# A change to a kernel

A Trainium2 kernel in raw Bass. Each change is traced through the code before it is run; then its result is given, and at the end why.

## The inputs

From the reference program:

~~~python
kernel_name = 'mk_adaln_d1_jaxref_r4_f7cf9a'
~~~

The reference program's inputs, by name, type and shape:

~~~text
L0_attn_x: float32 [4, 1024, 512]
L0_attn_ln1_g: float32 [512]
L0_attn_ln1_b: float32 [512]
L0_attn_ln2_g: float32 [512]
L0_attn_ln2_b: float32 [512]
L0_attn_tm_w: float32 [512]
L0_attn_tm_u: float32 [512]
L0_attn_tm_mu_r: float32 [512]
L0_attn_tm_mu_k: float32 [512]
L0_attn_tm_mu_v: float32 [512]
L0_attn_tm_Wr: float32 [512, 512]
L0_attn_tm_Wk: float32 [512, 512]
L0_attn_tm_Wv: float32 [512, 512]
L0_attn_tm_Wout: float32 [512, 512]
L0_attn_cm_mu_r: float32 [512]
L0_attn_cm_mu_k: float32 [512]
L0_attn_cm_Wr: float32 [512, 512]
L0_attn_cm_Wk: float32 [512, 512]
L0_attn_cm_Wv: float32 [512, 512]
L0_ffn_Wr: float32 [8, 512]
L0_ffn_Wg: float32 [8, 352, 512]
L0_ffn_Wu: float32 [8, 352, 512]
L0_ffn_Wd: float32 [8, 512, 352]
L0_ffn_Wsg: float32 [704, 512]
L0_ffn_Wsu: float32 [704, 512]
L0_ffn_Wsd: float32 [512, 704]
L0_c: float32 [4, 512]
L0_wmod: float32 [512, 3072]
~~~

## The kernel

This version passes the check below. Parts that the changes do not touch are left out, as marked.

~~~python
import math
from contextlib import ExitStack
import concourse.bass as bass
from concourse import mybir
ALU = mybir.AluOpType
ACT = mybir.ActivationFunctionType
AX = mybir.AxisListType
F32 = mybir.dt.float32
F32R = mybir.dt.float32r
I32 = mybir.dt.int32
P = 128
D = 512
C = D // P
B, T = 4, 1024
N = B * T
NT = N // P
TPB = T // P
EPS = 1e-5
E = 8
F = 352
FK = -(-F // P)
# ... lines 22 to 29 left out
SPLIT = 19
LAG = 4
# ... lines 32 to 40 left out
LN_1E8 = 18.420680743952367
# ... lines 42 to 46 left out
        self.sem = sem
        self.at = {name: i + 1 for i, name in enumerate(names)}
# ... lines 49 to 56 left out
    def __init__(self, pair, offset, count, first=0):
        self.pair, self.offset, self.count, self.first = pair, offset, count, first
# ... lines 59 to 67 left out
    def only(self, n):
        return self.pair is None and self.n == n
# ... lines 70 to 77 left out
ROUTED0 = 2 * SPLIT
# ... lines 79 to 150 left out
class Shelf:
    def __init__(self, nc, at):
        self.nc, self.at = nc, at
    def put(self, name, shape, dt=F32):
# ... lines 155 to 162 stand in the diff
    with eng.Fori(0, (high - low) // 2) as k:
        for j in range(2):
            body(Tile(k, low + j, NT))
    for t in range(high, JOIN):
        body(Tile(None, t, NT))
# ... lines 168 to 189 left out
def in_turn(*stages):
    def body(t):
        for stage_of, lag in stages:
            s = t.back(lag)
            if s.real():
                stage_of(s)
    lags = [lag for _, lag in stages]
    return max(0, -min(lags)), max(0, max(lags)), body
# ... lines 198 to 207 left out
        for stage_of, lag in stages:
# ... lines 209 to 212 left out
def build(nc, io, out):
    x_d = io["x"].rearrange("b t d -> (b t) d")
    out_d = out.rearrange("b t d -> (b t) d")
    def scratch(name, shape, dt=F32):
        return nc.dram_tensor(name, shape, dt).ap()
    mod_d = scratch("mod_rows", [B, 6 * D])
# ... lines 219 to 221 left out
    h3_d = scratch("h3_rows", [N, D])
# ... lines 223 to 226 left out
    with ctx:
        def sem(name):
            return ctx.enter_context(nc.semaphore(name))
# ... lines 230 to 233 left out
        def flat(ap):
            return ap.rearrange("p a b -> p (a b)")
        psum = [ctx.enter_context(nc.psum_tensor(f"bank{i}", [P, D], F32)) for i in range(8)]
# ... lines 237 to 254 left out
        vecs = consts.put("vecs", [P, 9, C])
# ... lines 256 to 259 left out
        G1, B1, G2, B2, MUR, MUK, MUV, MUR2, MUK2 = range(9)
        logits = consts.put("logits", [P, NT, 8])
        wrt = consts.put("wrt", [P, C, 8])
        wrt_hl = consts.put("wrt_hl", [P, C, 16], F32R)
        wrt_hi, wrt_lo = wrt_hl[:, :, 0:8], wrt_hl[:, :, 8:16]
# ... lines 265 to 280 stand in the diff
        mod1 = first.put("mod1", [P, B, 2, D])
        h_t = first.put("h_t", [P, 2, D])
        hh = first.put("hh", [P, 2, D])
# ... lines 284 to 290 stand in the diff
        z_t = stage[1][:, 0:D]
        sk_t = stage[1][:, D:2 * D]
        vk_t = stage[1][:, 2 * D:3 * D]
        rw_t = stage[1][:, 3 * D:4 * D]
# ... lines 295 to 300 stand in the diff
        zero_rows = first.put("zero_rows", [P, D])
# ... lines 302 to 305 left out
        mv1h = first.put("mv1h", [P, 2, 2])
# ... lines 307 to 315 stand in the diff
        for i in range(2):
            gu_hi.append(second.put(f"gu{i}_hi", [P, C, GU], F32R))
            gu_in.append(Shelf(nc, second.at).put(f"gu{i}_in", [P, C, GU]))
            gu_lo.append(second.put(f"gu{i}_lo", [P, C, GU], F32R))
# ... lines 320 to 332 left out
        second.at = max(second.at, w1_at + 8 * 4 * C * D + 4 * (2 * D + D + 8 * D))
# ... lines 334 to 345 left out
        sc_rows = second.put("sc_rows", [P, 2, D])
# ... lines 347 to 390 left out
        base = fourth.put("base", [P, NT, D])
# ... lines 392 to 402 left out
        steps_below = temp.put("steps_below", [P, NJ, E])
# ... lines 404 to 411 stand in the diff
        cb_out = raw[1][:, 0:4 * D].rearrange(by_pair, s=2, a=2)
        vec_in = sem("vec_in")
# ... lines 414 to 420 stand in the diff
        gb_in = sem("gb_in")
        x_in = pair_of_sems("x_in")
# ... lines 423 to 443 left out
        sc_out = pair_of_sems("sc_out")
        sc_last_in = pair_of_sems("sc_last_in")
        sc_last_out = sem("sc_last_out")
# ... lines 447 to 453 left out
        const_pool = sem("const_pool")
# ... lines 455 to 460 stand in the diff
        wsplit_lo = sem("wsplit_lo")
        lnx_vec = steps("lnx_vec", "stats", "moments")
        lnx_pool = steps("lnx_pool", "var", "rstd")
        lnh_vec = steps("lnh_vec", "scaled", "h", "stats", "moments")
# ... lines 465 to 512 left out
        route_vec = sem("route_vec")
# ... lines 514 to 530 left out
        SHARED_SPLITS = [("gu", 0), ("dn", 0), ("gu", 1), ("dn", 1)]
        SHARED_HI_STEP, SHARED_LO_STEP = [0, 2, 3, 4], [0, 3, 4, 5]
        def shared_split(part, i):
            return sh_split_lo, SHARED_SPLITS.index((part, i)) + 1
        def shared_halves(part, i):
            if part == "gu":
                return flat(gu_in[i][:]), flat(gu_hi[i][:]), flat(gu_lo[i][:])
# ... lines 538 to 546 stand in the diff
                pe.matmul(acc, act_hi[i], w_hi[i], start=(i == 0), stop=False)
                pe.matmul(acc, act_hi[i], w_lo[i], start=False, stop=False)
                last = pe.matmul(acc, act_lo[i], w_hi[i], start=False, stop=(i == chunks - 1))
            return last
        def chunks_of(ap, n=C):
            return [ap[:, c, :] for c in range(n)]
        def turn(pe, bank, rows):
            for c in range(C):
                last = pe.transpose(bank[:, c * P:(c + 1) * P], rows[:, c * P:(c + 1) * P], ident[:])
# ... lines 556 to 566 left out
        PS_LG = psum[3][:, F:F + 16]
        PS_RANK = psum[3][:, F + 16:F + 16 + (GT + 1) * E].rearrange("p (t e) -> p t e", e=E)
        def mod_t_ready(t):
            batch = t.n // TPB
            return mod_t_in[batch % 2], 16 * (batch // 2) + 16
# ... lines 572 to 580 stand in the diff
        PAD_ROWS_AT = len(GROUPS) * ROUTE_OPS + 3
        SHIFTS_AT = PAD_ROWS_AT + 35
# ... lines 583 to 593 left out
        def wait_a2(eng):
            eng.wait_ge(*lg_vec.done(NT - 1, "copied"))
            for p in range(2):
                eng.wait_ge(xres_out[p], 16 * (NT // 2))
                eng.wait_ge(h3_out[p], 16 * (NT // 2))
        def wait_routed(eng):
            for p in range(2):
                eng.wait_ge(ys_out[p], 16 * len(range(p, NU, 2)))
        PS_X, PS_G, PS_U, PS_H, PS_RT, PS_Y = psum[0], psum[1:3], psum[3:5], psum[5], psum[6], psum[7]
# ... lines 603 to 649 stand in the diff
                row = sp.snap(t.n * P) if t.pair is not None else t.n * P
                if t.back(2).real():
                    sp.wait_ge(*lnh_vec.done(t.back(2).n, "scaled"))
                sp.dma_start(x_t[:, t.p, :], x_d[bass.ds(row, P), :]).then_inc(x_in[t.p], 16)
# ... lines 654 to 662 left out
            def load_hin(t):
# ... lines 664 to 678 left out
            def first_x2(t):
# ... lines 680 to 683 left out
            def load_shared_gu(i):
                sp.dma_start(flat(gu_in[i][:]), io["sh_gu"][i]).then_inc(sw_in[i], 16)
            def shared_gate_up(t):
                if t.only(NT) or t.only(NT + 1):
# ... lines 688 to 694 stand in the diff
                sp.dma_start(dn_in[i][:, 0:whole, :],
                             io["sh_dn"][i][0:whole * P, :].rearrange("(k p) d -> p k d", p=P)).then_inc(sw_in[2 + i], 16)
                sp.dma_start(dn_in[i][0:F - whole * P, whole, :],
                             io["sh_dn"][i][whole * P:F, :]).then_inc(sw_in[2 + i], 16)
            def load_gb(batch):
                sp.dma_start(gb_t[:], mod_d[batch, 5 * D:6 * D].partition_broadcast(P)).then_inc(gb_in, 16)
# ... lines 701 to 752 left out
                sp.wait_ge(*base_vec.done(tile, "base"))
                sp.dma_start(xres_d[row:row + P, :], rs_t[:]).then_inc(rs_out, 16)
            def load_scattered(n):
                if n == 0:
                    sp.wait_ge(route_ones, 2)
                    sp.wait_ge(route_const, 4)
                if n >= 2:
                    sp.wait_ge(sc_out[n % 2], 32 * (n // 2))
                sp.wait_ge(h3_out[n % 2], 16 * (n // 2) + 16)
                sp.dma_start(sc_rows[:, n % 2, :], h3_d[n * P:(n + 1) * P, :]).then_inc(sc_in[n % 2], 16)
# ... lines 763 to 765 left out
            lead, _, channel_step = in_turn((load_mod, 0), (load_x2r, 0), (load_xr, 0), (load_shared, 0), (load_rs, LAG),
# ... lines 767 to 773 left out
            def time_step_and_gate_up(t):
                time_step(t)
# ... lines 776 to 782 stand in the diff
            for b in EARLY_BATCHES:
# ... lines 784 to 790 left out
            def load_gu(j):
                if j >= 2:
                    sp.wait_ge(*rw_lo_vec.done(j - 2, "gu_lo"))
                if j >= NJ:
                    load_raw_gu(sp, j % 2, io["sh_gu"][j - NJ])
                    return
                column = table_column(j)
                expert_of[j] = sp.value_load(eid[0:1, column:column + 1], min_val=0, max_val=E - 1)
                load_raw_gu(sp, j % 2, io["ex_gu"][bass.ds(expert_of[j], 1)].rearrange("a p c -> (a p) c"))
            def load_dn(j):
                if j >= 2:
                    sp.wait_ge(*rw_lo_vec.done(j - 2, "dn_lo"))
                if j >= NJ:
                    load_raw_dn(sp, j % 2, io["sh_dn"][j - NJ])
                else:
                    load_raw_dn(sp, j % 2, io["ex_dn"][bass.ds(expert_of[j], 1)].rearrange("a f d -> (a f) d"))
            def pad_rows(e):
                if e >= 2:
                    sp.wait_ge(pad_out[e % 2], 16 * (e // 2))
# ... lines 810 to 818 stand in the diff
            sp.wait_ge(*base_vec.done(FU - 1, "base"))
            sp.dma_start(xres_d[(FU - 1) * P:FU * P, :], rs_t[:]).then_inc(rs_out, 16)
            sp.wait_ge(pads_zero, 1)
# ... lines 822 to 841 stand in the diff
                first = sp.value_load(row_of_tile[0:1, column:column + 1], min_val=0,
                                      max_val=XS_ROWS - (P if is_single(j) else R))
                if k >= 2:
                    sp.wait_ge(*x_pe.done(k - 2, "turned"))
                sp.dma_start(ex_x[:, k % 2, :], xs_d[bass.ds(first + half * P, P), :]).then_inc(ex_in[k % 2], 16)
# ... lines 847 to 856 stand in the diff
                    sp.wait_ge(fb_in[n % 2], 16 * (n // 2))
                sp.dma_start(base[:, n, :], xres_d[n * P:(n + 1) * P, :]).then_inc(fb_in[n % 2], 16)
# ... lines 859 to 879 left out
            for n in range(2 * COMBINED_FIRST, NT):
                sp.wait_ge(*base_vec.done(n, "base"))
                sp.dma_start(out_d[n * P:(n + 1) * P, :], base[:, n, :]).then_inc(tail_out, 16)
# ... lines 883 to 886 left out
        def _(pool):
# ... lines 888 to 893 stand in the diff
            pool.memset(h1T[:, 1, :, P:P + 1], 0.0).then_inc(const_ready, 1)
            pool.wait_ge(const_pool, 2)
            pool.affine_select(out=ident[:], in_=ident[:], compare_op=ALU.not_equal, fill=1.0, base=0,
                               pattern=[[-1, P]], channel_multiplier=1).then_inc(const_ready, 1)
            pool.tensor_scalar(keep[:], keep_i[:], 0.0, None, ALU.is_gt).then_inc(const_ready, 1)
# ... lines 899 to 941 left out
            def scatter(n):
                pool.wait_ge(route_vec, (group_of(n) + 1) * ROUTE_OPS)
                pool.wait_ge(sc_in[n % 2], 16 * (n // 2) + 16)
                for k in range(2):
                    pool.indirect_dma_start(xs_d, bass.IndirectOffsetOnAxis(ap=slots[:, k, n:n + 1], axis=0),
                                            sc_rows[:, n % 2, :], None).then_inc(sc_out[n % 2], 16)
# ... lines 948 to 990 left out
            pool.iota(first_row_i[:, NPAIR:NJ, :], [[P, NSINGLE], [0, E]], base=0,
                      channel_multiplier=0).then_inc(table_const_i, 1)
            pool.wait_ge(table_const_i, 2)
# ... lines 994 to 1006 stand in the diff
            wait_routed(pool)
            for pair in range(NT // 2):
                for k, (rows, arrived) in enumerate(((cb_y1, y1_in), (cb_y2, y2_in))):
                    if pair >= 2:
                        pool.wait_ge(*(cb_vec.done(pair - 2, "both") if k else cb_act.done(pair - 2, "first")))
                    for a in range(2):
                        n = 2 * pair + a
                        pool.indirect_dma_start(rows[:, pair % 2, a, :], None, ys_d,
                                                bass.IndirectOffsetOnAxis(ap=out_slots[:, k, n:n + 1], axis=0)
# ... lines 1016 to 1030 stand in the diff
                    act.wait_ge(*mix_vec.done(t.back(1).n, "first_col"))
                for c in range(C):
                    last = act.activation(h1T[:, t.p, c, 1:P + 1], PS_T1[:, c * P:(c + 1) * P], ACT.Identity,
                                          bias=vecs[:, B1, c:c + 1], scale=vecs[:, G1, c:c + 1])
                last.then_inc(h1T_act.sem, 1)
            def mix_hi(t):
# ... lines 1037 to 1041 left out
            def sr(t):
# ... lines 1043 to 1046 left out
            def sk(t):
# ... lines 1048 to 1059 stand in the diff
                    act.wait_ge(*mix2_vec.done(t.back(1).n, "first_col"))
                for c in range(C):
                    last = act.activation(h2T[:, t.p, c, 1:P + 1], PS_T23[:, c * P:(c + 1) * P], ACT.Identity,
                                          bias=vecs[:, B2, c:c + 1], scale=vecs[:, G2, c:c + 1])
                last.then_inc(h2T_act.sem, 1)
# ... lines 1065 to 1176 left out
            def routed_x_hi(k):
                if k >= 2:
                    act.wait_ge(*u_pe.done(ROUTED0 + k - 2, "up"))
                else:
                    act.wait_ge(*u_pe.done(max(u for u in UNIT if UNIT[u].early and UNIT[u].x_slot == k), "up"))
                act.wait_ge(*x_pe.done(k, "turned"))
                act.activation(flat(ex_x_hi[k % 2]), PS_X[:], ACT.Copy).then_inc(x_act.sem, 1)
# ... lines 1184 to 1197 left out
                act.dma_start(ys_d[first:first + P, :], y_rows[:, k % 2, :]).then_inc(ys_out[k % 2], 16)
# ... lines 1199 to 1212 stand in the diff
                unit = UNIT[u]
# ... lines 1214 to 1226 left out
            def first_product(q):
# ... lines 1228 to 1236 left out
                for a in range(2):
                    n = 2 * q + a
                    last = act.activation(cb_out[:, p, a, :], cb_y1[:, p, a, :], ACT.Copy, scale=w1[:, n, :])
# ... lines 1240 to 1253 left out
                    store_y(NU - 2 + unit.half)
# ... lines 1255 to 1308 stand in the diff
            def x_moments(t):
                bridge(dve, 0, lnx_vec.done(t.n, "stats"))
# ... lines 1311 to 1316 stand in the diff
                                         ALU.mult).then_inc(lnh_vec.sem, 1)
            def h_of(t):
# ... lines 1319 to 1326 stand in the diff
                                         mod1[:, bass.ds(batch, 1), 0, :].rearrange("p a d -> p (a d)"), ALU.mult,
                                         ALU.add).then_inc(lnh_vec.sem, 1)
            def h_stats(t):
                dve.wait_ge(*lnh_vec.done(t.n, "h"))
                dve.bn_stats(st1h[:, t.p, :], h_t[:, t.p, :]).then_inc(lnh_vec.sem, 1)
            def h_moments(t):
                bridge(dve, 1, lnh_vec.done(t.n, "stats"))
                dve.bn_aggr(mv1h[:, t.p, :], st1h[:, t.p, :]).then_inc(lnh_vec.sem, 1)
            def hhat(t):
# ... lines 1336 to 1340 left out
            def first_col(t):
# ... lines 1342 to 1345 left out
            def mixes(t):
# ... lines 1347 to 1349 left out
                for m, mu in enumerate((MUR, MUK, MUV)):
                    for c in range(C):
                        last = dve.scalar_tensor_tensor(mix1[:, m, c, :], diff1[:, c, :], vecs[:, mu, c:c + 1],
                                                        h1T[:, t.p, c, 0:P], ALU.mult, ALU.add)
                last.then_inc(mix_vec.sem, 1)
            def mix_lo(t):
# ... lines 1356 to 1359 left out
            def z_of(t):
# ... lines 1361 to 1363 left out
                dve.tensor_tensor(z_t, PS_K[:], u_bc[:], ALU.add).then_inc(post_vec.sem, 1)
            def vk_of(t):
                dve.wait_ge(*rkv_pe.done(t.n, "v"))
                if t.back(1).real():
                    dve.wait_ge(*rw_pool.done(t.back(1).n, "rw"))
# ... lines 1369 to 1374 stand in the diff
            def x2_of(t):
# ... lines 1376 to 1386 stand in the diff
            def moments_2(t):
# ... lines 1388 to 1500 left out
                    dve.wait_ge(*base_vec.done(tile - 1, "base"))
# ... lines 1502 to 1699 left out
            def x_lo(k):
                dve.wait_ge(*x_act.done(k, "hi"))
                dve.tensor_tensor(flat(ex_x_lo[k % 2]), PS_X[:], flat(ex_x_hi[k % 2]).bitcast(F32),
                                  ALU.subtract).then_inc(x_vec.sem, 1)
# ... lines 1704 to 1709 left out
            def y_of_unit(k):
                if k >= 2:
                    dve.wait_ge(ys_out[k % 2], 16 * (k // 2))
                dve.wait_ge(*u_pe.done(ROUTED0 + k, "down"))
                dve.tensor_copy(y_rows[:, k % 2, :], PS_Y[:]).then_inc(y_row_vec.sem, 1)
# ... lines 1715 to 1722 stand in the diff
                hid_of(u)
                pieces(BEHIND_HID, u)
                if not unit.half:
                    if unit.n == FU:
# ... lines 1727 to 1732 stand in the diff
                if unit.k + 1 < NU:
                    x_lo(unit.k + 1)
# ... lines 1735 to 1744 left out
            def weighted(q):
# ... lines 1746 to 1748 left out
                for a in range(2):
                    last = dve.scalar_tensor_tensor(cb_out[:, p, a, :], cb_y2[:, p, a, :], w2[:, 2 * q + a, :],
# ... lines 1751 to 1792 left out
            hidlo_rows(UNITS - 1)
# ... lines 1794 to 1809 stand in the diff
                pe.wait_ge(*hh_vec.done(t.n, "hhat"))
                turn(pe, PS_T1, hh[:, t.p, :]).then_inc(t1_pe.sem, 1)
            def mixed_product(t, m, w, bank):
                return product(pe, bank[:], chunks_of(xm_hi[:, t.p, m]), chunks_of(xm_lo[:, t.p, m]),
                               chunks_of(hi[w]), chunks_of(lo[w]))
# ... lines 1815 to 1831 stand in the diff
                    pe.wait_ge(*rw_vec.done(t.back(1).n, "rw_lo"))
                pe.wait_ge(*rw_pool.done(t.n, "rw"))
                turn(pe, PS_TR, rw_t).then_inc(rw_pe.sem, 1)
# ... lines 1835 to 1844 stand in the diff
                    pe.wait_ge(*h2T_act.done(t.back(1).n, "h2T"))
# ... lines 1846 to 1852 left out
            def r2(t):
                if t.back(1).real():
# ... lines 1855 to 1860 stand in the diff
            def k2(t):
# ... lines 1862 to 1866 left out
                        chunks_of(lo["k2"])).then_inc(rk2_pe.sem, 1)
# ... lines 1868 to 1879 left out
                        chunks_of(lo["v2"])).then_inc(tk_pe.sem, 1)
# ... lines 1881 to 2033 left out
            def turn_rows(k):
                if k:
                    pe.wait_ge(*x_vec.done(k - 1, "lo"))
                pe.wait_ge(ex_in[k % 2], 16 * (k // 2) + 16)
                turn(pe, PS_X, ex_x[:, k % 2, :]).then_inc(x_pe.sem, 1)
# ... lines 2039 to 2048 stand in the diff
                if u == EARLY0 + 1:
# ... lines 2050 to 2077 left out
    io = {name: nc.dram_tensor("in_" + name, v.shape, mybir.dt.from_np(v.dtype), kind="ExternalInput").ap()
          for name, v in arrays.items()}
# ... lines 2080 to 2083 left out
~~~

## The check

Each version is built for the chip and then run in the instruction-level simulator with its race detector on. The run must end, and the outputs must be finite and agree with the reference within bounds. A version can fail by a data race, a semaphore race, a deadlock, NaN or inf, wrong values, a read of memory that it has not written, or a refusal by the build. The simulator fills memory that was never written with NaN and refuses most reads of bytes that still belong to an earlier tile.

## Change 1, to the kernel above

~~~diff
--- before.py
+++ after.py
@@ -155,8 +155,8 @@
         tensor = self.nc.alloc_sbuf_tensor_at(name, shape, dt, offset=self.at)
         self.at += -(-4 * math.prod(shape[1:]) // 32) * 32
         return tensor
-def time_mix(eng, lead, lag, body):
-    low = lag + 2 + lag % 2
+def time_mix(eng, lead, lag, body, low=None):
+    low = low or lag + 2 + lag % 2
     high = min(NT - lead, JOIN) // 2 * 2
     for t in range(-lead, low):
         body(Tile(None, t, NT))
@@ -265,16 +265,20 @@
         bridge_col = consts.put("bridge_col", [P, 4])
         W1 = ["r", "k", "v", "o"]
         W2 = ["r2", "k2", "v2"]
-        hi, lo = {}, {}
+        hi, lo, weight_in = {}, {}, {}
         w2_at = consts.at
         wmod = Shelf(nc, w2_at).put("wmod", [P, C, 6 * D])
         w2_shelf = Shelf(nc, w2_at)
         for w in W2:
-            hi[w], lo[w] = w2_shelf.put(f"w_{w}_hi", [P, C, D], F32R), w2_shelf.put(f"w_{w}_lo", [P, C, D], F32R)
+            hi[w] = w2_shelf.put(f"w_{w}_hi", [P, C, D], F32R)
+            weight_in[w] = Shelf(nc, w2_shelf.at).put(f"w_{w}_in", [P, C, D])
+            lo[w] = w2_shelf.put(f"w_{w}_lo", [P, C, D], F32R)
         w1_at = w2_shelf.at
         w1_shelf = Shelf(nc, w1_at)
         for w in W1:
-            hi[w], lo[w] = w1_shelf.put(f"w_{w}_hi", [P, C, D], F32R), w1_shelf.put(f"w_{w}_lo", [P, C, D], F32R)
+            hi[w] = w1_shelf.put(f"w_{w}_hi", [P, C, D], F32R)
+            weight_in[w] = Shelf(nc, w1_shelf.at).put(f"w_{w}_in", [P, C, D])
+            lo[w] = w1_shelf.put(f"w_{w}_lo", [P, C, D], F32R)
         first = w1_shelf
         x_t = first.put("x_t", [P, 2, D])
         xh = first.put("xh", [P, D])
@@ -284,7 +288,6 @@
         diff1 = first.put("diff1", [P, C, P])
         h1T = first.put("h1T", [P, 2, C, P + 1])
         xm_hi = first.put("xm_hi", [P, 2, 3, C, P], F32R)
-        last_stage = Shelf(nc, first.at).put("last_stage", [P, C * D])
         xm_lo = first.put("xm_lo", [P, 2, 3, C, P], F32R)
         stage = [first.put(f"stage{i}", [P, C * D]) for i in range(2)]
         mix1 = stage[0][:, 0:3 * D].rearrange("p (m c t) -> p m c t", m=3, c=C)
@@ -295,6 +298,8 @@
         sr_more = first.put("sr_more", [P, D])
         sr_t = [stage[0][:, 3 * D:4 * D], sr_more[:]]
         u_bc = first.put("u_bc", [P, D])
+        mod_home = Shelf(nc, first.at)
+        sa_rows, ca_rows = mod_home.put("sa_rows", [P, D]), mod_home.put("ca_rows", [P, D])
         rw_hi = first.put("rw_hi", [P, C, P], F32R)
         rw_lo = first.put("rw_lo", [P, C, P], F32R)
         hin_t = first.put("hin_t", [P, 2, D])
@@ -307,9 +312,13 @@
         rstd1h = first.put("rstd1h", [P, 2, 1])
         var1 = first.put("var1", [P, 2])
         cT = first.put("cT", [P, C, B])
+        ga_rows = first.put("ga_rows", [P, D])
         assert first.at <= nc.sbuf_usable_end
-        mod_rows = [ring[0:B, p, :] for ring in (h_t, hh, hin_t) for p in range(2)]
-        gate_sign, gate_neg = xh[0:B, :], flat(diff1[0:B, :, :])
+        ones_row = sr_more[0:1, 0:P]
+        SA, CA, GA, SB, CB, GB = range(6)
+        mod_rows = {SA: sa_rows[0:B, :], CA: ca_rows[0:B, :], GA: ga_rows[0:B, :], SB: hin_t[0:B, 0, :],
+                    CB: hin_t[0:B, 1, :], GB: ca_rows[0:B, :]}
+        gate_size = xh[0:B, :]
         second = Shelf(nc, w1_at)
         gu_hi, gu_lo, dn_hi, dn_lo = [], [], [], []
         gu_in, dn_in = [], []
@@ -404,8 +413,9 @@
         eid_f = temp.put("eid_f", [P, NJ, 1])
         row_f = temp.put("row_f", [P, NJ, 1])
         assert temp.at <= w2_at + 4 * (2 * RAW - D)
+        LAST_HOME = {24: 7, 25: 8, 26: 0, 27: 1, 28: 2, 29: 3, 30: 5, 31: 6}
         def last_rows(n):
-            return base[:, n - 26, :] if n < 30 else sc_rows[:, n % 2, :]
+            return base[:, LAST_HOME[n], :]
         by_pair = "p (s a d) -> p s a d"
         cb_y1 = raw[0][:, 0:4 * D].rearrange(by_pair, s=2, a=2)
         cb_y2 = raw[0][:, 4 * D:8 * D].rearrange(by_pair, s=2, a=2)
@@ -414,7 +424,7 @@
         c_in = sem("c_in")
         wmod_in = [sem(f"wmod_in{q}") for q in range(3)]
         u_in = sem("u_in")
-        w_in = [sem(f"w_in{i}") for i in range(3)]
+        w_in = [sem(f"w_in{i}") for i in range(len(W1))]
         mod_out = sem("mod_out")
         mod1_in = sem("mod1_in")
         mod_t_in = pair_of_sems("mod_t_in")
@@ -455,6 +465,7 @@
         const_ready = sem("const_ready")
         silu_c = sem("silu_c")
         mod_mm = sem("mod_mm")
+        mod_act = sem("mod_act")
         mod_vec = sem("mod_vec")
         u_ready = sem("u_ready")
         wsplit_hi = sem("wsplit_hi")
@@ -538,9 +549,10 @@
             return flat(dn_in[i][:]), flat(dn_hi[i][:]), flat(dn_lo[i][:])
         ORDER = W1 + W2
         NW = len(ORDER)
-        staged = [stage[i % 2][:] for i in range(NW - 1)]
-        staged.append(last_stage[:])
-        staged_in = [(w_in[i % 2], 16 * (i // 2) + 16) for i in range(NW - 1)] + [(w_in[2], 16)]
+        def weight_arrived(w):
+            return w_in[ORDER.index(w) % len(W1)], 16 * (ORDER.index(w) // len(W1)) + 16
+        def split_at(w):
+            return ORDER.index(w) + 1
         def product(pe, acc, act_hi, act_lo, w_hi, w_lo):
             chunks = len(act_hi)
             for i in range(chunks):
@@ -572,9 +584,16 @@
         def wait_h_rows(eng):
             for p in range(2):
                 eng.wait_ge(h_out[p], 16 * (NT // 2))
-        MOD_AT = [1, 2, 7, 8, 9, 14]
-        MOD_DONE = MOD_AT[-1]
-        CONSTS = 5
+        GATE_OPS = 4
+        MOD_BANK = {SA: psum[0], CA: psum[1], GA: psum[3], SB: psum[4], CB: psum[5], GB: psum[7]}
+        MOD_TURN = {SA: 1, CA: 2, GA: 5, SB: 6, CB: 7, GB: 8}
+        SPREAD_TURN = {SA: 3, CA: 4}
+        MOD_COPIED = {SA: 1, CA: 2, SB: 5, CB: 6}
+        SPREAD = psum[6:8]
+        SPLIT_IN_STEP = {-4: ["r", "k"], -2: ["v"], 0: ["o"], 5: ["r2"], 8: ["k2"], 11: ["v2"]}
+        GATE_IN_STEP = {1: GA, 2: GB}
+        SPLITS_DONE = 12
+        CONSTS = 6
         ROUTE_OPS = 25
         ROUTE_LESS_MAX, ROUTE_HOT, ROUTE_RANK = 2, 17, 19
         EARLY_BATCHES = range(FU // TPB, (SPLIT - 1) // TPB + 1)
@@ -603,47 +622,49 @@
         block = ctx.enter_context(nc.Block())
         @block.sync
         def _(sp):
-            names = ["ln1_g", "ln1_b", "ln2_g", "ln2_b", "mu_r", "mu_k", "mu_v", "mu_r2", "mu_k2"]
             def load_wmod(q):
                 for c in range(C):
                     sp.dma_start(wmod[:, c, 2 * q * D:2 * (q + 1) * D],
                                  io["wmod"][c * P:(c + 1) * P, 2 * q * D:2 * (q + 1) * D]).then_inc(wmod_in[q], 16)
-            def load_weight(i):
-                if 2 <= i < NW - 1:
-                    sp.wait_ge(wsplit_lo, i - 1)
-                sp.dma_start(staged[i].rearrange("p (c n) -> p c n", c=C),
-                             io["w_" + ORDER[i]].rearrange("(c p) n -> p c n", p=P)).then_inc(staged_in[i][0], 16)
-            def store_mod(m):
-                sp.wait_ge(mod_vec, MOD_AT[m])
-                sp.dma_start(mod_d[:, m * D:(m + 1) * D], mod_rows[m]).then_inc(mod_out, 16)
+            def load_weight(w):
+                sp.dma_start(weight_in[w][:], io["w_" + w].rearrange("(c p) n -> p c n", p=P)).then_inc(w_in[ORDER.index(w) % len(W1)], 16)
+            def store_mod(m, stored):
+                sp.dma_start(mod_d[:, m * D:(m + 1) * D], mod_rows[m]).then_inc(stored, 16)
             sp.dma_start(cT[:], io["cT"].rearrange("(c p) b -> p c b", p=P)).then_inc(c_in, 16)
+            sp.dma_start(x_t[:, 0, :], x_d[0:P, :]).then_inc(x_in[0], 16)
             load_wmod(0)
-            load_weight(0)
-            load_weight(1)
+            load_weight("r")
+            load_weight("k")
+            sp.dma_start(x_t[:, 1, :], x_d[P:2 * P, :]).then_inc(x_in[1], 16)
             load_wmod(1)
+            load_weight("v")
             load_wmod(2)
-            for t in range(2):
-                sp.dma_start(x_t[:, t, :], x_d[t * P:(t + 1) * P, :]).then_inc(x_in[t], 16)
-            store_mod(0)
-            store_mod(1)
-            for i in range(2, len(W1)):
-                load_weight(i)
-            sp.wait_ge(mod_out, 32)
-            for b in range(B):
-                sp.dma_start(flat(mod1[:, b]), mod_d[b, 0:2 * D].partition_broadcast(P)).then_inc(mod1_in, 16)
-            for m in range(2, 6):
-                store_mod(m)
-            for i in range(len(W1), NW - 1):
-                load_weight(i)
+            load_weight("o")
+            sp.dma_start(u_bc[:], io["u"].partition_broadcast(P)).then_inc(u_in, 16)
+            for m in (SA, CA):
+                sp.wait_ge(mod_act, MOD_COPIED[m])
+                store_mod(m, mod_out)
             sp.wait_ge(*lnh_vec.done(0, "scaled"))
             sp.dma_start(x_t[:, 0, :], x_d[2 * P:3 * P, :]).then_inc(x_in[0], 16)
-            sp.dma_start(u_bc[:], io["u"].partition_broadcast(P)).then_inc(u_in, 16)
-            sp.dma_start(wrt[:], io["wrT"].rearrange("(c p) e -> p c e", p=P)).then_inc(vec_in, 16)
-            for i, name in enumerate(names):
-                sp.dma_start(vecs[:, i, :], io[name].rearrange("(c p) -> p c", p=P),
-                             allow_slow_non_contiguous=True).then_inc(vec_in, 16)
-            load_weight(NW - 1)
-            sp.wait_ge(mod_out, 96)
+            sp.wait_ge(mod_out, 32)
+            for b in range(1, B):
+                sp.dma_start(flat(mod1[:, b]), mod_d[b, 0:2 * D].partition_broadcast(P)).then_inc(mod1_in, 16)
+            def later_mod(t):
+                if t.only(0):
+                    sp.wait_ge(mod_act, MOD_COPIED[CB])
+                    store_mod(SB, mod_out)
+                    store_mod(CB, mod_out)
+                    sp.wait_ge(mod_mm, MOD_TURN[GB])
+                    for w in W2:
+                        load_weight(w)
+                if t.only(2):
+                    sp.wait_ge(mod_out, 64)
+                if t.only(3):
+                    sp.wait_ge(mod_vec, 2 * GATE_OPS)
+                    store_mod(GA, mod_out)
+                    store_mod(GB, mod_out)
+                if t.only(4):
+                    sp.wait_ge(mod_out, 96)
             def load_x(t):
                 if t.pair is None and t.n < 3:
                     return
@@ -688,7 +709,7 @@
                     sp.wait_ge(*rkv_pe.done(NT - 1, "v"))
                     load_shared_gu(t.n - NT)
             time_lead, time_lag, time_step = in_turn((store_x2, 3), (load_x, -5), (store_h, -3), (spare_rows, 0),
-                                                     (load_hin, 2), (first_x2, 0))
+                                                     (later_mod, 0), (load_hin, 2), (first_x2, 0))
             time_mix(sp, time_lead, time_lag, time_step)
             def load_shared_dn(i):
                 whole = FK - 1
@@ -776,7 +797,7 @@
                 shared_gate_up(t)
             joined(lead, time_lag, time_step_and_gate_up, channel_step_and_rows)
             def load_last_scattered(n):
-                sp.dma_start(last_rows(n), h3_d[n * P:(n + 1) * P, :]).then_inc(sc_last_in[n // 30], 16)
+                sp.dma_start(last_rows(n), h3_d[n * P:(n + 1) * P, :]).then_inc(sc_last_in[int(n >= 28)], 16)
             sp.wait_ge(*tk_pe.done(NT - 1, "cv"))
             def load_mod3(b, arrived):
                 sp.dma_start(mod3[:, b, :], mod_d[b, 5 * D:6 * D].partition_broadcast(P)).then_inc(arrived, 16)
@@ -810,9 +831,7 @@
                 first = sp.value_load(pad_row[0:1, e:e + 1], min_val=e * REGION, max_val=e * REGION + N)
                 sp.dma_start(xs_d[bass.ds(first, P), :], y_rows[:, 0, :]).then_inc(pad_out[e % 2], 16)
             wait_a2(sp)
-            for n in range(24, 26):
-                load_scattered(n)
-            for n in range(26, 30):
+            for n in range(24, NT):
                 load_last_scattered(n)
             for n in range(FU, FU + 2):
                 load_residual(n)
@@ -822,20 +841,14 @@
             sp.wait_ge(route_vec, PAD_ROWS_AT)
             for e in range(E // 2):
                 pad_rows(e)
-            for n in range(30, NT):
-                sp.wait_ge(sc_out[n % 2], 32 * 13)
-                load_last_scattered(n)
-            for e in range(E // 2, E):
-                pad_rows(e)
             sp.wait_ge(raw_pad, 2)
             sp.wait_ge(route_done, 1)
             load_gu(0)
             load_dn(0)
+            for e in range(E // 2, E):
+                pad_rows(e)
             for n in range(FU + 2, SPLIT):
                 load_residual(n)
-            sp.wait_ge(route_vec, SHIFTS_AT)
-            load_gu(1)
-            load_dn(1)
             def load_rows(k):
                 j, half = UNIT[ROUTED0 + k].load, UNIT[ROUTED0 + k].half
                 column = table_column(j)
@@ -847,10 +860,14 @@
             sp.wait_ge(h3T_out, 16 * NT)
             for p in range(2):
                 sp.wait_ge(pad_out[p], 16 * (E // 2))
-                sp.wait_ge(sc_out[p], 32 * 13)
-            sp.wait_ge(sc_last_out, 32 * (NT - 26))
-            for k in range(3):
+                sp.wait_ge(sc_out[p], 32 * 12)
+            sp.wait_ge(sc_last_out, 32 * (NT - 24))
+            for k in range(2):
                 load_rows(k)
+            sp.wait_ge(route_vec, SHIFTS_AT)
+            load_gu(1)
+            load_dn(1)
+            load_rows(2)
             sp.wait_ge(rs_out, 16 * FU)
             def load_base(n):
                 if n >= 2:
@@ -888,6 +905,7 @@
             pool.memset(ident[:], 0.0).then_inc(const_pool, 1)
             pool.iota(keep_i[:].rearrange("p (t c) -> p t c", c=C), [[0, NT // TPB], [1, TPB], [0, C]], base=0,
                       channel_multiplier=0).then_inc(const_pool, 1)
+            pool.memset(sr_more[:, 0:P], 1.0).then_inc(const_ready, 1)
             pool.memset(zero_rows[:], 0.0).then_inc(zeroed, 1)
             pool.memset(eps[:], EPS).then_inc(const_ready, 1)
             pool.memset(minus_half[:], -0.5).then_inc(const_ready, 1)
@@ -994,13 +1012,11 @@
             pool.tensor_copy(first_row[:], first_row_i[:]).then_inc(table_const, 1)
             def scatter_last(n):
                 pool.wait_ge(route_vec, (group_of(n) + 1) * ROUTE_OPS)
-                pool.wait_ge(sc_last_in[n // 30], 64 if n < 30 else 32)
+                pool.wait_ge(sc_last_in[int(n >= 28)], 64)
                 for k in range(2):
                     pool.indirect_dma_start(xs_d, bass.IndirectOffsetOnAxis(ap=slots[:, k, n:n + 1], axis=0),
                                             last_rows(n), None).then_inc(sc_last_out, 16)
-            for n in range(24, 26):
-                scatter(n)
-            for n in range(26, NT):
+            for n in range(24, NT):
                 scatter_last(n)
             pool.wait_ge(*rw_lo_vec.done(NJ, "dn_lo"))
             pool.wait_ge(slots_done, 1)
@@ -1016,15 +1032,48 @@
                                                 ).then_inc(arrived[pair % 2], 16)
         @block.scalar
         def _(act):
+            names = ["ln1_g", "ln1_b", "ln2_g", "ln2_b", "mu_r", "mu_k", "mu_v", "mu_r2", "mu_k2"]
+            def load_vector(i):
+                act.dma_start(vecs[:, i, :], io[names[i]].rearrange("(c p) -> p c", p=P),
+                              allow_slow_non_contiguous=True).then_inc(vec_in, 16)
+            def split_hi(w):
+                act.wait_ge(*weight_arrived(w))
+                act.activation(flat(hi[w][:]), flat(weight_in[w][:]), ACT.Copy).then_inc(wsplit_hi, 1)
+            def mod_row(m):
+                act.wait_ge(mod_mm, MOD_TURN[m])
+                act.activation(mod_rows[m], MOD_BANK[m][0:B, :], ACT.Copy,
+                               bias=1.0 if m in (CA, CB) else 0.0).then_inc(mod_act, 1)
+            def first_batch(m):
+                act.wait_ge(mod_mm, SPREAD_TURN[m])
+                act.activation(mod1[:, 0, m, :], SPREAD[m][:], ACT.Copy).then_inc(mod_act, 1)
             act.wait_ge(c_in, 16)
             act.activation(cT[:], cT[:], ACT.Silu).then_inc(silu_c, 1)
-            for i, w in enumerate(ORDER):
-                act.wait_ge(*staged_in[i])
-                if w == W2[0]:
-                    act.wait_ge(mod_mm, 6)
-                act.activation(flat(hi[w][:]), staged[i], ACT.Copy).then_inc(wsplit_hi, 1)
-            act.wait_ge(vec_in, 160)
-            act.activation(wrt_hi, wrt[:], ACT.Copy).then_inc(wsplit_hi, 1)
+            for i in (G1, B1, MUR, MUK, MUV):
+                load_vector(i)
+            split_hi("r")
+            mod_row(SA)
+            split_hi("k")
+            mod_row(CA)
+            for m in (SA, CA):
+                first_batch(m)
+            act.wait_ge(vec_in, 80)
+            for i in (G2, B2, MUR2, MUK2):
+                load_vector(i)
+            act.dma_start(wrt[:], io["wrT"].rearrange("(c p) e -> p c e", p=P)).then_inc(vec_in, 16)
+            def opening(t):
+                if t.only(-2):
+                    split_hi("v")
+                if t.only(-1):
+                    mod_row(SB)
+                    mod_row(CB)
+                    split_hi("o")
+                for step, weights in SPLIT_IN_STEP.items():
+                    if step > 0 and t.only(step - 1):
+                        for w in weights:
+                            split_hi(w)
+                if t.only(SPLITS_DONE - 2):
+                    act.wait_ge(vec_in, 160)
+                    act.activation(wrt_hi, wrt[:], ACT.Copy).then_inc(wsplit_hi, 1)
             def h1T_of(t):
                 act.wait_ge(*t1_pe.done(t.n, "turned"))
                 if t.back(1).real():
@@ -1048,12 +1097,17 @@
                 act.wait_ge(*post_vec.done(t.n, "z"))
                 act.activation(sk_t, z_t, ACT.Sigmoid).then_inc(sk_act.sem, 1)
             def rwhi(t):
+                if t.only(0):
+                    act.wait_ge(mod_out, 32)
                 if t.back(1).real():
                     act.wait_ge(*rw_pe.done(t.back(1).n, "out"))
                 act.wait_ge(*rw_pe.done(t.n, "turned"))
                 act.activation(flat(rw_hi[:]), PS_TR[:], ACT.Copy).then_inc(rw_act.sem, 1)
-            time_lead, time_lag, time_step = in_turn((sk, 1), (sr, 0), (rwhi, 2), (mix_hi, -1), (h1T_of, -2))
-            time_mix(act, time_lead, time_lag, time_step)
+            time_lead, time_lag, stages_of = in_turn((sk, 1), (sr, 0), (rwhi, 2), (mix_hi, -1), (h1T_of, -2))
+            def time_step(t):
+                stages_of(t)
+                opening(t)
+            time_mix(act, time_lead, time_lag, time_step, SPLITS_DONE)
             def h2T_of(t):
                 act.wait_ge(*t2_pe.done(t.n, "turned"))
                 if t.back(1).real():
@@ -1199,14 +1253,13 @@
             for u in range(EARLY0, ROUTED0):
                 unit = UNIT[u]
                 hidhi(u - 1)
-                if u == ROUTED0 - 1:
-                    routed_x_hi(0)
                 for piece in HI_FIRST[u]:
                     expert_hi(*piece)
                 silu(u, unit.slot)
                 if unit.half and unit.n + 2 < SPLIT:
                     act.wait_ge(*u_pe.done(u, "up"))
                     load_turned(unit.n + 2)
+            routed_x_hi(0)
             act.wait_ge(h3T_out, 16 * NT)
             expert_hi(0, "dn")
             for u in range(ROUTED0, LATE0):
@@ -1255,54 +1308,39 @@
             hidhi(UNITS - 1)
         @block.vector
         def _(dve):
-            def split_lo(i):
-                w = ORDER[i]
-                dve.wait_ge(wsplit_hi, i + 1)
-                dve.tensor_tensor(flat(lo[w][:]), staged[i], flat(hi[w][:]).bitcast(F32),
+            def split_lo(w):
+                dve.wait_ge(wsplit_hi, split_at(w))
+                dve.tensor_tensor(flat(lo[w][:]), flat(weight_in[w][:]), flat(hi[w][:]).bitcast(F32),
                                   ALU.subtract).then_inc(wsplit_lo, 1)
-            def mod_row(m):
-                dve.wait_ge(mod_mm, m + 1)
-                step = MOD_AT[m - 1] if m else 0
-                if m in (GA, GB):
-                    dve.wait_ge(mod_vec, step)
-                    dve.tensor_scalar(gate_sign, psum[m][0:B, :], 0.0, 2.0, ALU.is_ge, ALU.mult).then_inc(mod_vec, 1)
-                    dve.tensor_scalar(gate_neg, psum[m][0:B, :], -1.0, 0.25, ALU.mult, ALU.max).then_inc(mod_vec, 1)
-                    dve.wait_ge(mod_vec, step + 2)
-                    dve.tensor_scalar(gate_sign, gate_sign, -1.0, None, ALU.add).then_inc(mod_vec, 1)
-                    dve.tensor_tensor(gate_neg, psum[m][0:B, :], gate_neg, ALU.max).then_inc(mod_vec, 1)
-                    dve.wait_ge(mod_vec, step + 4)
-                    dve.tensor_tensor(mod_rows[m], gate_sign, gate_neg, ALU.mult).then_inc(mod_vec, 1)
-                else:
-                    dve.tensor_scalar(mod_rows[m], psum[m][0:B, :], 1.0 if m in (CA, CB) else 0.0, None,
-                                      ALU.add).then_inc(mod_vec, 1)
-            SA, CA, GA, SB, CB, GB = range(6)
-            split_lo(0)
-            split_lo(1)
-            mod_row(SA)
-            mod_row(CA)
-            mod_row(GA)
-            split_lo(2)
-            mod_row(SB)
-            mod_row(CB)
-            mod_row(GB)
-            split_lo(3)
+            def gate_row(m):
+                bank, rows = MOD_BANK[m][0:B, :], mod_rows[m]
+                step = GATE_OPS * (m == GB)
+                dve.wait_ge(mod_mm, MOD_TURN[m])
+                if m == GB:
+                    dve.wait_ge(mod_out, 32)
+                    dve.wait_ge(mod_vec, GATE_OPS)
+                dve.tensor_scalar(rows, bank, 0.0, 2.0, ALU.is_ge, ALU.mult).then_inc(mod_vec, 1)
+                dve.tensor_scalar(gate_size, bank, -1.0, 0.25, ALU.mult, ALU.max).then_inc(mod_vec, 1)
+                dve.wait_ge(mod_vec, step + 2)
+                dve.tensor_tensor(gate_size, bank, gate_size, ALU.max).then_inc(mod_vec, 1)
+                dve.wait_ge(mod_vec, step + 3)
+                dve.scalar_tensor_tensor(rows, rows, -1.0, gate_size, ALU.add, ALU.mult).then_inc(mod_vec, 1)
             dve.wait_ge(const_ready, CONSTS)
-            dve.wait_ge(mod_vec, MOD_DONE)
-            dve.wait_ge(mod1_in, 16 * B)
-            def split_staged(t):
-                if t.pair is None and t.n == 0:
-                    for i in range(len(W1), NW - 1):
-                        split_lo(i)
-                    dve.wait_ge(wsplit_lo, NW - 1)
-            def split_last(t):
-                if t.pair is None and t.n == 0:
-                    split_lo(NW - 1)
+            def opening(t):
+                if t.pair is not None:
+                    return
+                for w in SPLIT_IN_STEP.get(t.offset, ()):
+                    split_lo(w)
+                if t.offset in GATE_IN_STEP:
+                    gate_row(GATE_IN_STEP[t.offset])
+                if t.only(-1):
+                    dve.wait_ge(u_in, 16)
+                    dve.tensor_scalar(u_bc[:], u_bc[:], LN_1E8, None, ALU.add).then_inc(u_ready, 1)
+                if t.only(0):
+                    dve.wait_ge(u_ready, 1)
+                if t.only(SPLITS_DONE - 1):
                     dve.wait_ge(wsplit_hi, NW + 1)
                     dve.tensor_tensor(wrt_lo, wrt[:], wrt_hi.bitcast(F32), ALU.subtract).then_inc(wsplit_lo, 1)
-                    dve.wait_ge(u_in, 16)
-                    dve.wait_ge(wsplit_lo, NW + 1)
-                    dve.tensor_scalar(u_bc[:], u_bc[:], LN_1E8, None, ALU.add).then_inc(u_ready, 1)
-                    dve.wait_ge(u_ready, 1)
             def x_stats(t):
                 dve.wait_ge(x_in[t.p], 16 * t.half + 16)
                 dve.bn_stats(st1[:, t.p, :], x_t[:, t.p, :]).then_inc(lnx_vec.sem, 1)
@@ -1311,6 +1349,10 @@
                 dve.bn_aggr(mv1[:, t.p, :], st1[:, t.p, :]).then_inc(lnx_vec.sem, 1)
             def scaled(t):
                 batch = t.n // TPB
+                if t.only(0):
+                    dve.wait_ge(mod_act, SPREAD_TURN[CA])
+                elif t.only(TPB):
+                    dve.wait_ge(mod1_in, 16 * (B - 1))
                 dve.wait_ge(*lnx_vec.done(t.n, "moments"))
                 dve.scalar_tensor_tensor(xh[:], x_t[:, t.p, :], mv1[:, t.p, 0:1],
                                          mod1[:, bass.ds(batch, 1), 1, :].rearrange("p a d -> p (a d)"), ALU.subtract,
@@ -1319,8 +1361,6 @@
                 batch = t.n // TPB
                 if t.back(2).real():
                     dve.wait_ge(h_out[t.p], 16 * t.half)
-                elif t.n == 0:
-                    dve.wait_ge(mod_out, 96)
                 dve.wait_ge(*lnx_pool.done(t.n, "rstd"))
                 dve.wait_ge(*lnh_vec.done(t.n, "scaled"))
                 dve.scalar_tensor_tensor(h_t[:, t.p, :], xh[:], rstd1[:, t.p, :],
@@ -1369,6 +1409,8 @@
                 dve.wait_ge(*sk_act.done(t.n, "sk"))
                 dve.tensor_tensor(vk_t, PS_V[t.p][:], sk_t, ALU.mult).then_inc(post_vec.sem, 1)
             def rwlo(t):
+                if t.only(0):
+                    dve.wait_ge(mod_out, 96)
                 dve.wait_ge(*rw_act.done(t.n, "rw_hi"))
                 dve.tensor_tensor(flat(rw_lo[:]), PS_TR[:], flat(rw_hi[:]).bitcast(F32),
                                   ALU.subtract).then_inc(rw_vec.sem, 1)
@@ -1376,11 +1418,20 @@
                 dve.wait_ge(*rw_pe.done(t.n, "out"))
                 dve.wait_ge(hin_in[t.p], 16 * t.half + 16)
                 dve.tensor_tensor(hin_t[:, t.p, :], PS_O[:], hin_t[:, t.p, :], ALU.add).then_inc(x2_vec.sem, 1)
-            time_lead, time_lag, time_step = in_turn(
+            time_lead, time_lag, later_stages = in_turn(
                 (first_col, -1), (z_of, 1), (x2_of, 3), (x_stats, -4), (scaled, -3), (hhat, -2), (h_of, -3),
-                (x_moments, -4), (split_last, -1), (mixes, -1), (h_stats, -3), (vk_of, 1), (rwlo, 2), (h_moments, -3),
-                (split_staged, -3), (mix_lo, -1))
-            time_mix(dve, time_lead, time_lag, time_step)
+                (x_moments, -4), (mixes, -1), (h_stats, -3), (vk_of, 1), (rwlo, 2), (h_moments, -3),
+                (mix_lo, -1))
+            _, _, first_stages = in_turn(
+                (first_col, -1), (hhat, -2), (scaled, -3), (h_of, -3), (h_stats, -3), (h_moments, -3),
+                (x_stats, -4), (x_moments, -4), (mixes, -1), (mix_lo, -1))
+            def time_step(t):
+                if t.pair is None and t.offset < 0:
+                    first_stages(t)
+                else:
+                    later_stages(t)
+                opening(t)
+            time_mix(dve, time_lead, time_lag, time_step, SPLITS_DONE)
             def stats_2(t):
                 dve.wait_ge(x2_in[t.p], 16 * t.half + 16)
                 dve.bn_stats(st2[:, t.p, :], x2_t[:, t.p, :]).then_inc(ln2_vec.sem, 1)
@@ -1715,8 +1766,6 @@
             for u in range(EARLY0, ROUTED0):
                 unit = UNIT[u]
                 hidlo_rows(u - 1)
-                if u == ROUTED0 - 1:
-                    x_lo(0)
                 pieces(BEFORE_HID, u)
                 for piece in LO_BEFORE[u]:
                     expert_lo(*piece)
@@ -1727,6 +1776,7 @@
                         base_fused(FU - 1, 2 * FU - 1, True)
                     else:
                         base_of(unit.n - 1)
+            x_lo(0)
             expert_lo(0, "dn")
             for u in range(ROUTED0, LATE0):
                 unit = UNIT[u]
@@ -1794,16 +1844,27 @@
             base_of(NT - 1)
         @block.tensor
         def _(pe):
-            pe.wait_ge(silu_c, 1)
-            for m in range(6):
-                if m % 2 == 0:
-                    pe.wait_ge(wmod_in[m // 2], 16 * C)
+            def mod_product(m):
+                pe.wait_ge(wmod_in[m // 2], 16 * C)
                 for c in range(C):
-                    last = pe.matmul(psum[m][0:B, :], cT[:, c, :], wmod[:, c, m * D:(m + 1) * D], start=(c == 0),
+                    last = pe.matmul(MOD_BANK[m][0:B, :], cT[:, c, :], wmod[:, c, m * D:(m + 1) * D], start=(c == 0),
                                      stop=(c == C - 1))
                 last.then_inc(mod_mm, 1)
+            pe.wait_ge(silu_c, 1)
             pe.wait_ge(const_ready, CONSTS)
-            pe.wait_ge(mod_vec, MOD_DONE)
+            for m in (SA, CA):
+                mod_product(m)
+            for m in (SA, CA):
+                pe.wait_ge(mod_act, MOD_COPIED[m])
+                pe.matmul(SPREAD[m][:], ones_row, mod_rows[m][0:1, :], start=True, stop=True).then_inc(mod_mm, 1)
+            mod_product(GA)
+            def opening(t):
+                if t.only(-2):
+                    mod_product(SB)
+                if t.only(-1):
+                    mod_product(CB)
+                    pe.wait_ge(mod_act, SPREAD_TURN[CA])
+                    mod_product(GB)
             def t1(t):
                 if t.back(1).real():
                     pe.wait_ge(*h1T_act.done(t.back(1).n, "h1T"))
@@ -1815,17 +1876,22 @@
             def r(t):
                 if t.back(1).real():
                     pe.wait_ge(*sr_act.done(t.back(1).n, "sr"))
-                if t.pair is None and t.n == 0:
-                    pe.wait_ge(wsplit_lo, NW + 1)
+                if t.only(0):
+                    pe.wait_ge(wsplit_lo, split_at("r"))
                 pe.wait_ge(*mix_vec.done(t.n, "mix_lo"))
                 mixed_product(t, 0, "r", PS_R).then_inc(rkv_pe.sem, 1)
             def k(t):
                 if t.back(1).real():
                     pe.wait_ge(*post_vec.done(t.back(1).n, "z"))
+                if t.only(0):
+                    pe.wait_ge(wsplit_lo, split_at("k"))
                 mixed_product(t, 1, "k", PS_K).then_inc(rkv_pe.sem, 1)
             def v(t):
                 if t.back(2).real():
                     pe.wait_ge(*post_vec.done(t.back(2).n, "vk"))
+                if t.only(0):
+                    pe.wait_ge(wsplit_lo, split_at("v"))
+                    pe.wait_ge(mod_act, MOD_COPIED[CB])
                 mixed_product(t, 2, "v", PS_V[t.p]).then_inc(rkv_pe.sem, 1)
             def trw(t):
                 if t.back(1).real():
@@ -1835,10 +1901,16 @@
             def o(t):
                 if t.back(1).real():
                     pe.wait_ge(*x2_vec.done(t.back(1).n, "x2"))
+                if t.only(0):
+                    pe.wait_ge(wsplit_lo, split_at("o"))
+                    pe.wait_ge(mod_vec, GATE_OPS)
                 pe.wait_ge(*rw_vec.done(t.n, "rw_lo"))
                 product(pe, PS_O[:], chunks_of(rw_hi), chunks_of(rw_lo), chunks_of(hi["o"]),
                         chunks_of(lo["o"])).then_inc(rw_pe.sem, 1)
-            time_lead, time_lag, time_step = in_turn((r, 0), (trw, 2), (k, 0), (t1, -2), (v, 0), (o, 2))
+            time_lead, time_lag, stages_of = in_turn((r, 0), (trw, 2), (k, 0), (t1, -2), (v, 0), (o, 2))
+            def time_step(t):
+                stages_of(t)
+                opening(t)
             time_mix(pe, time_lead, time_lag, time_step)
             def t2(t):
                 if t.back(1).real():
@@ -1855,6 +1927,7 @@
                     pe.wait_ge(*post2_act.done(t.back(1).n, "sr2"))
                 else:
                     pe.wait_ge(*sr_act.done(NT - 1, "sr"))
+                    pe.wait_ge(wsplit_lo, NW + 1)
                 pe.wait_ge(*mix2_vec.done(t.n, "mix_lo"))
                 product(pe, PS_R2[:], chunks_of(xm2_hi[:, 0]), chunks_of(xm2_lo[:, 0]), chunks_of(hi["r2"]),
                         chunks_of(lo["r2"])).then_inc(rk2_pe.sem, 1)
@@ -2039,10 +2112,10 @@
             for u in range(EARLY0, UNITS):
                 if ROUTED0 <= u < LATE0 - 1:
                     turn_rows(u + 1 - ROUTED0)
-                elif u == ROUTED0 - 1:
-                    turn_rows(0)
                 turn_hid(u - 1)
                 up(u)
+                if u == ROUTED0 - 1:
+                    turn_rows(0)
                 if u == EARLY0:
                     fused_last_down(u - 1)
                     continue
~~~

### Trace

1. Hunks in diff order.
   - `time_mix` gains a `low` argument.
   - `weight_in[w]` aliases `lo[w]`; `last_stage` goes.
   - `sa_rows`/`ca_rows` alias `rw_hi`/`rw_lo`; `ga_rows`, `ones_row`, the `mod_rows` dict and `gate_size` = `xh[0:B]` are new.
   - `LAST_HOME`; four `w_in`; new `mod_act`; helpers `weight_arrived`, `split_at`.
   - `MOD_BANK`, `MOD_TURN`, `SPREAD_TURN`, `MOD_COPIED`, `SPLIT_IN_STEP`, `GATE_IN_STEP`, `SPLITS_DONE`, `CONSTS` 5→6.
   - SP: prologue rewritten, `later_mod` added, last scatter tiles and routed loads reordered.
   - Pool: ones memset; `scatter_last` from 24.
   - ACT: the splits from v on and the mod rows SB and CB are in `opening`; `rwhi` waits `mod_out`; `routed_x_hi(0)` moved.
   - DVE: `gate_row`, `opening`, `first_stages`/`later_stages`; `rwlo` waits `mod_out`; `x_lo(0)` moved.
   - PE: `mod_product`, spread matmuls, `opening`, new waits in `r`, `k`, `v`, `o`, `r2`; `turn_rows(0)` moved.

2. Weight space. `wmod` is 4·6·512·4 = 49152 bytes per partition. W2 needs 3·2·4·512·4 = 49152, so the W2 loads overwrite `wmod`. SP issues them after `sp.wait_ge(mod_mm, MOD_TURN[GB])`, which is 8, the count after the last `mod_product`. The overlay is ordered.

3. Could two loads in flight share `w_in[2]` (v, then v2)? ACT waits for v in `split_hi("v")` at tile -2, then makes `mod_row(CB)`, the sixth `mod_act`. SP waits `mod_act` 6 before the W2 loads. The r and k loads are consumed before `mod_act` 1 and 2. Index 3 (o) has one load. No shared count is ambiguous.

4. Split order. ACT raises `wsplit_hi` for r, k, v (-2), o (-1), r2 (4), k2 (7), v2 (10), then `wrt` (10). That is `ORDER`, so `split_at(w)` names the right count. DVE's `split_lo` reads `weight_in` and writes `lo` at equal addresses, element for element, after the hi copy.

5. `mod_act` sequence: SA 1, CA 2, first batch 3 and 4, SB 5, CB 6. `mod_mm`: SA 1, CA 2, spreads 3 and 4, GA 5, SB 6, CB 7, GB 8. The product for GB reuses `psum[7]`, which held `SPREAD[1]`, after `pe.wait_ge(mod_act, SPREAD_TURN[CA])`, that is 4, when ACT has read it. The spread is a K=1 fp32 matmul of [1,128] by [1,512] into a whole bank, one bank in size, which is legal.

6. `ones_row` is written by Pool's memset of `sr_more`, counted in `const_ready` 6; PE waits for `CONSTS` 6 before the spreads. ACT's first write to `sr_more`, through `sr_t[1]`, comes later than `mod_act` 4. Bytes are written before use.

7. First trips. At t=-4 DVE does x stats of tile 0 and splits r and k. At t=-3 `scaled(0)` waits `mod_act` 4, which depends on PE and ACT prologues; neither waits on DVE there. At t=-2 `hhat(0)` lets PE's t1(0) go, after which PE runs SB. At t=-1 PE runs CB and GB. ACT's `mod_row(SB)` and `mod_row(CB)` follow. The opening reaches t=0 without a cycle.

8. Gate rows. `GATE_IN_STEP = {1: GA, 2: GB}`, and `time_step` ends with `opening(t)`. So GA is computed after `later_stages` of t=1 (`mod_vec` to 4), and GB after `later_stages` of t=2 (`mod_vec` to 8). GB's own waits: `mod_mm` 8, `mod_out` 32, `mod_vec` 4, all reachable by then.

9. Does the alias of GB's row with `rw_lo` get ordered? `rwlo` has `if t.only(0): dve.wait_ge(mod_out, 96)`. It sits in `later_stages` as `(rwlo, 2)`. `in_turn` calls it with `t.back(2)`. A negative lag runs ahead, as `max(0, -min(lags))` becomes the lead, so a positive lag of 2 means tile t-2. Tile 0 of `rwlo` is met at t=2, inside `later_stages(2)`.

10. Who brings `mod_out` to 96? SA and CA give 32, SB and CB give 64. The last 32 come from `store_mod(GA, mod_out)` and `store_mod(GB, mod_out)`, both behind `sp.wait_ge(mod_vec, 2 * GATE_OPS)`, that is 8. The only increments of `mod_vec` printed are the four in each `gate_row`.
    - With GA alone the count is 4.
    - GB's four come from `opening` of t=2, which DVE issues after `later_stages(2)` returns, hence after the `rwlo(0)` wait.
    - VectorE is strict FIFO, as the Trainium skill's PSUM page says of its queue, so the blocked wait cannot be passed by the later GB instructions.

11. Might another path let it go? `first_stages` lacks `rwlo`, but it is used only for `t.offset < 0`. `opening` at t=2 is keyed on the body's own offset, 2, not a shifted one. `low` = 12 makes t=2 an unrolled tile with `pair` None, so `only(0)` holds for its shifted tile. Nothing skips the wait or moves GB forward. The cycle is DVE `rwlo(0)` → `mod_out` 96 → SP → `mod_vec` 8 → DVE `gate_row(GB)`, behind `rwlo(0)`. It stands on every schedule.

12. Remaining places. `o(0)` on PE waits `mod_vec` 4, met at t=1. `gate_size` overwrites `xh` after `h_stats` has waited for `h_of`, which read it. `scaled` of tile 8 waits `mod1_in` 48, three loads. `LAST_HOME` maps 24–31 to eight distinct `base` rows; the tail's `sc_out` 32·12 and `sc_last_out` 32·8 agree with 24 and 8 tiles. Phase-A bank names are left out, so bank sharing with GB's `psum[7]` stays open. The total of `first` cannot be formed.

13. Weighing. The wait cycle of steps 9–11 is certain and is met at DVE's step 2, early in the first phase; the earlier prologue lines were ordered in steps 2–7. Possible bank sharing is unproved. The forecast is a hang.

Verdict before the run: it deadlocks (chance of passing: 4 in 100).

### Result

The version failed with a data race.

~~~text
RaceCondition: Single-core race (core 0)
WRITE(xh_93) without proper synchronization with prior op READ(xh_93) which is DVE instruction #100, but this WRITE is only synchronized with DVE instructions through #99.
Prior Instruction I-7588 : DVE TensorScalarPtr wait:S[mod_vec]>=3 out=[dt.float32@ga_rows_119_set:[[512, 4], [1, 512]]] in=[dt.float32@ga_rows_119_set:[[512, 4], [1, 512]], -1, dt.float32@xh_93_set:[[512, 4], [1, 512]]] op0=AluOpType.add reverse0=False op1=AluOpType.mult reverse1=False apply_transpose=False is_tensor_scalar_addr=False is_scalar_tensor_tensor=True is_tensor_tensor_scan=False negate_second_output=False  update:S[mod_vec]++1
Current Instruction I-7597 : DVE TensorScalarPtr wait:S[lnx_vec]>=12 out=[dt.float32@xh_93_set:[[512, 128], [1, 512]]] in=[dt.float32@x_t_92_set+512:[[1024, 128], [1, 512]], dt.float32@mv1_112_set+2:[[4, 128], [1, 1]], dt.float32@mod1_94_set+512:[[4096, 128], [1, 512]]] op0=AluOpType.subtract reverse0=False op1=AluOpType.mult reverse1=False apply_transpose=False is_tensor_scalar_addr=False is_scalar_tensor_tensor=True is_tensor_tensor_scan=False negate_second_output=False  update:S[lnh_vec]++1
~~~

## Trying a fix

The message sets DVE #100, the last op of `gate_row(GA)` (wait `mod_vec` 3, reads `xh` as `gate_size`), against `scaled(5)` (`lnx_vec` 12, writes `xh`). GA runs in `opening(1)`; `scaled(5)` opens step 2, and nothing between waits for `mod_vec` 4, since queue order alone does not complete a read. The change's `gate_size` alias set it off. A wait at the end of `gate_row` covers both gates. Behind it stands the cycle of steps 9 to 11: `rwlo(0)` in step 2 precedes GB. Moving GB alone is not enough: SP stores both gates at tile 3, after `load_x` for tile 8 waits for `scaled(6)`, which DVE reaches only after `rwlo(0)`. Gates in steps 0 and 1, stored at SP's tile 2, break both cycles.

~~~diff
--- before.py
+++ after.py
@@ -592,5 +592,5 @@
         SPREAD = psum[6:8]
         SPLIT_IN_STEP = {-4: ["r", "k"], -2: ["v"], 0: ["o"], 5: ["r2"], 8: ["k2"], 11: ["v2"]}
-        GATE_IN_STEP = {1: GA, 2: GB}
+        GATE_IN_STEP = {0: GA, 1: GB}
         SPLITS_DONE = 12
         CONSTS = 6
@@ -660,5 +660,4 @@
                 if t.only(2):
                     sp.wait_ge(mod_out, 64)
-                if t.only(3):
                     sp.wait_ge(mod_vec, 2 * GATE_OPS)
                     store_mod(GA, mod_out)
@@ -1326,4 +1325,5 @@
                 dve.wait_ge(mod_vec, step + 3)
                 dve.scalar_tensor_tensor(rows, rows, -1.0, gate_size, ALU.add, ALU.mult).then_inc(mod_vec, 1)
+                dve.wait_ge(mod_vec, step + GATE_OPS)
             dve.wait_ge(const_ready, CONSTS)
             def opening(t):
~~~

The added wait makes `mod_vec` 4 and 8 known to DVE before `scaled` writes `xh` again. GB is finished in step 1, SP waits `mod_out` 64 and then `mod_vec` 8 at tile 2, so `mod_out` reaches 96 while DVE stands at `rwlo(0)`. SP's `load_x(7)` needs only `scaled(5)`, which comes before `rwlo(0)`. The left-out `store_h` and `spare_rows` likely need nothing later. Counts stay the same; a bank clash or a later hidden fault remains the risk. Chance of passing: 75 in 100.

The patched version passed the check.

The run confirms that the patched version passes; it was not run on a chip. The patch cures the race with a real wait. It keeps the change but runs each gate one step earlier and holds SP at tile 2 for both, and neither move was tested alone. The cause's "`scaled(5)` opens step 2" is false: `first_col`, `z_of` and `x_stats` come before it. The forecast guessed at the left-out `store_h` and `spare_rows`. GB's own `mod_vec` 4 wait is now redundant. The cause also says that the `gate_size` alias set the race off, but the alias alone did not: `gate_sign` already borrowed `xh` before the change. What was new is that the gates run inside the loop and that the wait for `MOD_DONE` is gone.

## Why change 1 failed

The check does not take DVE program order as order between a read and a later write of the same bytes; that rule comes from the message. A borrower of `xh` therefore needs a completion wait before the owner writes again. Before the change `dve.wait_ge(mod_vec, MOD_DONE)` gave it.

The second fault, read from the code and met by no run, has its own rule: a wait must not stand in front of work, on its own engine or on one it depends on, that supplies its count.

Harm on a chip is unclear. The Trainium skill's VectorE page reports stale data for a read-after-write, where one intervening DVE op removes the staleness. This fault is a write-after-read, and at least tile 6's `bn_stats` lies between the gate's read and the write.

The trace in hindsight. Step 12 stopped short: "`gate_size` overwrites `xh` after `h_stats` has waited for `h_of`, which read it." That is true, but it checked only entry into the borrowed bytes, not the owner's next write after the last gate read. The waits that left with the removed prologue were not listed.

Step 13 ranked the hang first. In the `later_stages` tuple `(scaled, -3)` stands before `(rwlo, 2)`, so at t=2 the race is met first.

The cycle of steps 9 to 11 still follows from the code, though no run reached it. The trace stopped at GB's place on DVE and did not follow SP, whose store at tile 3 stands behind a second cycle. The patched version finishes both gates by step 1 and stores them at tile 2, ahead of what `rwlo(0)` blocks.

To carry over. When a live buffer serves as scratch and a change moves either its users or the waits around them, check both ends: that the owner's last read is waited for before the scratch write, and that the scratch's last read is waited for before the owner's next write, even on one engine. List the waits that left with any removed block. When a wait cycle is found, follow every engine in it, since moving one link may leave another.
